# A change to a kernel

A Trainium2 kernel in Tile. Each change is traced through the code before it is run; then its result is given, and at the end why.

## The inputs

From the reference program:

~~~python
kernel_name = 'mk_gnn_resnorm_d1_gnn_r8_220b8f'
_drawn_inputs = setup_inputs
def setup_inputs(seed: int=0):
    np.random.seed(seed)
    _w = jnp.asarray
    def _rec_inputs():
        import jax
        import jax.numpy as jnp
        _gk = jax.random.key(seed)
        x = -0.0005121 + 1.001 * jax.random.normal(jax.random.fold_in(_gk, 1), (6250, 64), jnp.float32)
        _s = jax.random.randint(jax.random.fold_in(_gk, 2), (100000,), 0, 6250, jnp.int32)
        _d = jax.random.randint(jax.random.fold_in(_gk, 3), (100000,), 0, 6250, jnp.int32)
        _loop = jnp.arange(6250, dtype=jnp.int32)
        src = jnp.concatenate([_s, _d, _loop])
        dst = jnp.concatenate([_d, _s, _loop])
        _o = jnp.argsort(dst, stable=True)
        src = src[_o]
        dst = dst[_o]
        edge_attr_64 = -8.16379e-05 + 0.999858 * jax.random.normal(jax.random.fold_in(_gk, 11), (206250, 64), jnp.float32)
        return (x, src, dst, edge_attr_64)
    x, src, dst, edge_attr_64 = _rec_inputs()
    def _L0_gnn_setup():
        import jax, jax.numpy as jnp
        import numpy as np
        N = 6250
        EG = 200000
        IN = 64
        OUT = 64
        H = 4
        D = OUT // H
        key = jax.random.key(seed)
        ks = jax.random.split(key, 12)
        s = 1.0 / np.sqrt(IN)
        return {'x': jax.random.normal(ks[0], (N, IN), jnp.float32), 'edge_attr': jax.random.normal(ks[1], (EG, IN), jnp.float32), 'edge_index': jax.random.randint(ks[2], (2, EG), 0, N, jnp.int32), 'Wq': jax.random.uniform(ks[3], (OUT, IN), jnp.float32, -s, s), 'bq': jax.random.uniform(ks[4], (OUT,), jnp.float32, -s, s), 'Wk': jax.random.uniform(ks[5], (OUT, IN), jnp.float32, -s, s), 'bk': jax.random.uniform(ks[6], (OUT,), jnp.float32, -s, s), 'We': jax.random.uniform(ks[7], (OUT, IN), jnp.float32, -s, s), 'be': jax.random.uniform(ks[8], (OUT,), jnp.float32, -s, s), 'Wv': jax.random.uniform(ks[9], (OUT, IN), jnp.float32, -s, s), 'bv': jax.random.uniform(ks[10], (OUT,), jnp.float32, -s, s)}
    _L0_gnn_all = _L0_gnn_setup()
    _L0_gnn_in = {k: v for k, v in _L0_gnn_all.items() if k in ('Wq', 'bq', 'Wk', 'bk', 'We', 'be', 'Wv', 'bv')}
    del _L0_gnn_all
    return {'x': x, 'src': src, 'dst': dst, 'edge_attr_64': edge_attr_64, 'L0_gnn_Wq': _L0_gnn_in['Wq'], 'L0_gnn_bq': _L0_gnn_in['bq'], 'L0_gnn_Wk': _L0_gnn_in['Wk'], 'L0_gnn_bk': _L0_gnn_in['bk'], 'L0_gnn_We': _L0_gnn_in['We'], 'L0_gnn_be': _L0_gnn_in['be'], 'L0_gnn_Wv': _L0_gnn_in['Wv'], 'L0_gnn_bv': _L0_gnn_in['bv']}
def setup_inputs(seed=0):
    import zlib
    import numpy as np
    out = dict(_drawn_inputs(seed))
    spreads = {}
    factors = {'L0_gnn_bq': 2.919}
    for name, (base, spread) in spreads.items():
        noise = np.random.default_rng([zlib.crc32(name.encode()), seed]).standard_normal(out[name].shape)
        drawn = base * np.exp(spread * noise) if base else spread * noise
        out[name] = jnp.asarray(drawn.astype(out[name].dtype))
    for name, factor in factors.items():
        out[name] = (out[name] * factor).astype(out[name].dtype)
    return out
~~~

## The kernel

This version passes the check below.

~~~python
from contextlib import ExitStack
import concourse.bass as bass
import concourse.tile as tile
from concourse import mybir
from concourse._compat import with_exitstack
F32 = mybir.dt.float32
BF16 = mybir.dt.bfloat16
I32 = mybir.dt.int32
AF = mybir.ActivationFunctionType
OP = mybir.AluOpType
AX = mybir.AxisListType
P = 128
N = 6250
C = 64
H = 4
D = C // H
E = 206250
T = -(-E // P)
G = 8
NG = -(-T // G)
STEPS = [(g, 2) for g in range(0, NG - 8, 2)] + [(g, 1) for g in range(NG - 8, NG)]
NS = len(STEPS)
NR2 = 112
ONES = NS - 8
LG = 2
RG = 16
NB = 50
NR = P * NB
RING = 8
STEP = 31
SLACK = 27
BATCHES = 16, 32, 47
KEYS = 26 * 8
W = 42
CB = 10
KVB = 5
XG = 4
TB = 4
PAD = N
SPARE = N + 1
TABLES = 4
BIG = N // P
REST = N - BIG * P
def tiles_of(g):
    return min(G, T - g * G)
def tiles_in(s):
    return sum(tiles_of(g) for g in groups_of(s))
def groups_of(s):
    return range(STEPS[s][0], STEPS[s][0] + STEPS[s][1])
AHEAD = 3
BATCH = 4
FIRST = 2 * AHEAD + 1
LAST = (NG - FIRST + 1) // 4
CUTS = 0, 4, 7, 10, 13, 16, 19, 22, 25
MOST = 4
PIECES = (0, 1), (2, 3), (4, 5), (6, 7)
def place_of(g):
    s = max(s for s in range(NS) if STEPS[s][0] <= g)
    return s, (g - STEPS[s][0]) * G
def is_picked(g, j):
    return g % 2 == 1 and FIRST <= g < FIRST + 4 * LAST and j >= tiles_of(g) - 2
def about_where(g):
    return STEP * g + g // 32
def layer_norm(nc, pool, acc, p, b):
    mean = pool.tile([P, b], F32, name="mean")[:p]
    nc.vector.tensor_reduce(mean, acc, axis=AX.X, op=OP.add)
    nc.vector.tensor_scalar(mean, mean, 1.0 / C, None, op0=OP.mult)
    nc.vector.tensor_sub(acc, acc, mean[:, :, None].to_broadcast([p, b, C]))
    sq = pool.tile([P, b, C], F32, name="sq")[:p]
    nc.scalar.activation(sq, acc, AF.Square)
    var = pool.tile([P, b], F32, name="var")[:p]
    nc.vector.tensor_reduce(var, sq, axis=AX.X, op=OP.add)
    nc.vector.tensor_scalar(var, var, 1.0 / C, 1e-5, op0=OP.mult, op1=OP.add)
    nc.scalar.activation(var, var, AF.Sqrt)
    nc.vector.reciprocal(var, var)
    nc.vector.tensor_mul(acc, acc, var[:, :, None].to_broadcast([p, b, C]))
@with_exitstack
def tile_gnn(ctx: ExitStack, tc: tile.TileContext, x, xT, wT, bias, beT, weT, eT, src, src_rows, dst,
             dst_rows, out):
    nc = tc.nc
    consts = ctx.enter_context(tc.tile_pool(name="consts", bufs=1))
    dram = ctx.enter_context(tc.tile_pool(name="dram", bufs=1, space=bass.MemoryType.DRAM))
    ctx.enter_context(tc.manual_schedule())
    kv_tab = dram.tile([NR, 2 * C], F32, name="kv_tab")
    q3_tab = dram.tile([NR, 3 * C], BF16, name="q3_tab")
    key_tab = dram.tile([NR2, 2 * G * P], BF16, name="key_tab")
    kv_v = kv_tab.rearrange("(p b) c -> p b c", p=P)
    q3_v = q3_tab.rearrange("(p b) (i c) -> p b i c", p=P, i=3)
    src_i = consts.tile([P, T], I32, name="src_i")
    dst_i = consts.tile([P, T], I32, name="dst_i")
    kvs = [consts.tile([P, 2 * G, 2 * C], F32, name=f"kv{i}") for i in range(KVB)]
    def kv_of(g):
        s = max(s for s in range(NS) if STEPS[s][0] <= g)
        j = (g - STEPS[s][0]) * G
        return kvs[s % KVB][:, j:j + G, :]
    diff = consts.tile([P, P], I32, name="diff")
    nc.gpsimd.iota(diff, pattern=[[1, P]], base=0, channel_multiplier=-1)
    row_i = consts.tile([P, 1], I32, name="row_i")
    nc.gpsimd.iota(row_i, pattern=[[0, 1]], base=0, channel_multiplier=1)
    ident = consts.tile([P, P], F32, name="ident")
    ident_b = consts.tile([P, P], BF16, name="ident_b")
    row = consts.tile([P, 1], F32, name="row")
    row3 = consts.tile([P, 1], F32, name="row3")
    from_row = consts.tile([P, 1], F32, name="from_row")
    upper = consts.tile([P, 1], F32, name="upper")
    half_b = consts.tile([P, 1], BF16, name="half_b")
    row_b = consts.tile([P, 1], BF16, name="row_b")
    minus_row3 = consts.tile([P, 1], F32, name="minus_row3")
    one_p = consts.tile([P, 1], F32, name="one_p")
    ones_b = consts.tile([3, P], BF16, name="ones_b")
    key = consts.tile([P, T, 2], BF16, name="key")
    key_i = consts.tile([P, KEYS], I32, name="key_i")
    base = consts.tile([2, NR2], I32, name="base")
    above = consts.tile([P, 7, 32], F32, name="above")
    below = consts.tile([P, 7, 32], F32, name="below")
    n_wide = consts.tile([1, 1], I32, name="n_wide")
    we_sb = consts.tile([P, 2 * C], F32, name="we_sb")
    be_p = consts.tile([3, G, C], BF16, name="be_p")
    wkv = consts.tile([P, 2, 2 * C], F32, name="wkv")
    w2 = consts.tile([P, 2 * C], F32, name="w2")
    bkv_p = consts.tile([3, 2, 2 * C], BF16, name="bkv_p")
    parts = consts.tile([P, NB // 2, 3, 2, C], BF16, name="parts")
    be_col = consts.tile([P, 1], F32, name="be_col")
    acc = consts.tile([P, RING, C], F32, name="acc")
    loads = ctx.enter_context(tc.tile_pool(name="loads", bufs=4))
    windows = ctx.enter_context(tc.tile_pool(name="windows", bufs=8))
    B = BIG + 1
    y = consts.tile([P, B, C], F32, name="y")
    y_flat = y.rearrange("p b c -> p (b c)")
    early = y_flat.bitcast(BF16)
    early_to = [early[:3 * W, k * G * P:(k + 1) * G * P].rearrange("p (j e) -> p j e", j=G) for k in range(4)]
    early_from = early[:, 4 * G * P:4 * G * P + BATCH * P]
    early_odd = y_flat[:, 2 * G * P + BATCH * P // 2:][:, :BATCH * P].bitcast(I32)
    ET, QW, at = {}, {}, {}
    SRC, FROM, ODD, KB, TO = ({} for _ in range(5))
    def fetch_edges(q):
        lo, hi = q * LG * G // 2, min((q + 1) * LG * G, T) // 2
        et = loads.tile([P, LG * G // 2, P], F32, name="et")
        nc.sync.dma_start(et[:, :hi - lo, :], eT[:, lo:hi, :])
        for g in range(q * LG, min((q + 1) * LG, NG)):
            ET[g] = et[:, (g % LG) * G // 2:(g % LG + 1) * G // 2, :]
    def fetch_queries(g):
        if g % RG == 0:
            for i in range(2):
                _, vs = nc.values_load_multi_w_load_instructions(
                    base[i:i + 1, g // 2:(g + RG) // 2], engines=[mybir.EngineType.SP], min_val=0,
                    max_val=N, skip_runtime_bounds_check_because="the least of some destinations")
                for k, v in enumerate(vs):
                    at[g + 2 * k + i] = v
        QW[g] = windows.tile([3 * W, C], BF16, name="qw")
        nc.sync.dma_start(QW[g], q3_tab[bass.ds(at[g], W), :].rearrange("n (i c) -> (n i) c", i=3))
    def fetch_sources(m, pool):
        if m < LAST:
            SRC[m] = pool.tile([P, BATCH * P], I32, name="srcs")
            nc.sync.dma_start(SRC[m], src_rows[m:m + 1, :].to_broadcast([P, BATCH * P]))
    def sources(m, from_, odd):
        if m < LAST:
            FROM[m], ODD[m] = from_, odd
            nc.scalar.activation(FROM[m], SRC[m], AF.Identity, bias=from_row, scale=0.5)
            nc.vector.tensor_scalar(ODD[m], SRC.pop(m), 1, None, op0=OP.bitwise_and)
    def fetch_keys(g, pool):
        n = tiles_of(g) * P
        KB[g] = pool.tile([3 * W, G * P], BF16, name="kb", bufs=4)
        nc.sync.dma_start(KB[g][:, :n], key_tab[g // 2:g // 2 + 1, g % 2 * G * P:][:, :n]
                          .to_broadcast([3 * W, n]))
    def onehot_rows(g, to):
        n = tiles_of(g)
        TO[g] = to
        nc.scalar.activation(TO[g][:, :n, :],
                             KB.pop(g)[:, :n * P].rearrange("p (j e) -> p j e", j=n),
                             AF.Square, bias=minus_row3[:3 * W])
    def onehot_rows_rest(g):
        n = tiles_of(g)
        nc.scalar.activation(TO[g][:, :n, :], TO[g][:, :n, :], AF.Relu, bias=one_p[:3 * W],
                             scale=-1.0)
    def keys(t0):
        n = min(KEYS, T - t0)
        nc.vector.tensor_scalar(key_i[:, :n], dst_i[:, t0:t0 + n], P - 1, None, op0=OP.bitwise_and)
        nc.vector.tensor_copy(key[:, t0:t0 + n], key_i[:, :n, None].to_broadcast([P, n, 2]))
    with tc.tile_pool(name="nodes", bufs=1) as nodes, \
            tc.tile_pool(name="chunks", bufs=2) as chunks, \
            tc.tile_pool(name="npsum", bufs=4, space=bass.MemoryType.PSUM) as npsum:
        nc.vector.memset(acc, 0.0)
        about_i = nodes.tile([NG // 2, 2], I32, name="about_i")
        nc.gpsimd.iota(about_i, pattern=[[STEP, 2]], base=0, channel_multiplier=2 * STEP)
        from_i = nodes.tile([P, 7, 32], I32, name="from_i")
        nc.gpsimd.iota(from_i, pattern=[[32 * STEP + 1, 7], [STEP, 32]], base=P - SLACK,
                       channel_multiplier=0)
        over_i = nodes.tile([P, 6], I32, name="over_i")
        nc.gpsimd.iota(over_i, pattern=[[-16, 6]], base=-16, channel_multiplier=1)
        three_i = nodes.tile([P, W], I32, name="three_i")
        nc.gpsimd.iota(three_i, pattern=[[-3, W]], base=-3, channel_multiplier=1)
        src_x = nodes.tile([P, XG * G], I32, name="src_x")
        nc.scalar.dma_start(src_x, src[:, :XG * G])
        w_sb = nodes.tile([C + 1, 3 * C], F32, name="w_sb")
        nc.sync.dma_start(w_sb[:C, :], wT)
        nc.sync.dma_start(w_sb[C:C + 1, :], bias)
        tables = ExitStack()
        tab = tables.enter_context(tc.tile_pool(name="tables", bufs=1))
        xT_sb = tab.tile([C + 1, NR], F32, name="xT_sb")
        rows_i = tab.tile([NR2, 2, G * P], I32, name="rows_i")
        key_rows = tab.tile([NR2, 2, G * P], BF16, name="key_rows")
        for i in range(NB // CB):
            s = slice(i * CB * P, (i + 1) * CB * P)
            (nc.scalar, nc.sync)[i % 2].dma_start(xT_sb[:C, s], xT[:, s])
            nc.vector.memset(xT_sb[C:C + 1, s], 1.0)
            if i == 0:
                nc.vector.tensor_scalar(w_sb[:, :C], w_sb[:, :C], 1.0 / D ** 0.5, None, op0=OP.mult)
        nc.vector.memset(wkv, 0.0)
        for i in range(2):
            nc.sync.dma_start(wkv[i * C:(i + 1) * C, i, :], wT[:, :2 * C])
        bkv_all = nodes.tile([P, 2 * C], F32, name="bkv_all")
        nc.sync.dma_start(bkv_all, bias[:, :2 * C].to_broadcast([P, 2 * C]))
        bkv_sb = nodes.tile([3, 2 * C], F32, name="bkv_sb")
        nc.sync.dma_start(bkv_sb, bias[:, :2 * C].to_broadcast([3, 2 * C]))
        be_sb = nodes.tile([3, C], F32, name="be_sb")
        nc.sync.dma_start(be_sb, beT.to_broadcast([3, C]))
        for i in range(2):
            nc.sync.dma_start(be_col[i * C:(i + 1) * C, :], beT.rearrange("o c -> c o"))
        nc.vector.memset(we_sb, 0.0)
        nc.sync.dma_start(we_sb[:C, :C], weT)
        nc.sync.dma_start(we_sb[C:, C:], weT)
        x_rows = kvs[KVB - 1].rearrange("p t (u c) -> p (t u) c", u=2)
        XS = [x_rows[:, g * G:(g + 1) * G, :] for g in range(XG)]
        for g in range(XG):
            for j in range(G):
                nc.gpsimd.indirect_dma_start(
                    out=XS[g][:, j, :], out_offset=None, in_=x[:, :],
                    in_offset=bass.IndirectOffsetOnAxis(ap=src_x[:, g * G + j:g * G + j + 1], axis=0))
        nc.vector.tensor_scalar(ident, diff, 0.0, None, op0=OP.is_equal)
        nc.vector.tensor_copy(ident_b, ident)
        nc.vector.tensor_copy(row, row_i)
        about = nodes.tile([NG // 2, 2], F32, name="about")
        nc.vector.tensor_copy(about, about_i)
        over = nodes.tile([P, 6], F32, name="over")
        nc.vector.tensor_scalar(over, over_i, -0.5, None, op0=OP.is_gt)
        more32 = nodes.tile([P, 1], F32, name="more32")
        nc.vector.tensor_reduce(more32, over, axis=AX.X, op=OP.add)
        nc.vector.tensor_scalar(about, about, more32[:NG // 2], None, op0=OP.add)
        three = nodes.tile([P, W], F32, name="three")
        nc.vector.tensor_scalar(three, three_i, -0.5, None, op0=OP.is_gt)
        nc.vector.tensor_reduce(row3, three, axis=AX.X, op=OP.add)
        nc.vector.tensor_scalar(row3, row3, 3.0, None, op0=OP.mult)
        nc.vector.tensor_scalar(minus_row3, row3, -1.0, None, op0=OP.mult)
        nc.vector.tensor_scalar(from_row, row, -float(NB // 2), P + 0.75, op0=OP.mult, op1=OP.add)
        nc.vector.tensor_scalar(upper, row, C - 0.5, None, op0=OP.is_gt)
        nc.vector.tensor_copy(row_b, row_i)
        nc.vector.tensor_scalar(row_i, row_i, 1, None, op0=OP.arith_shift_right)
        nc.vector.tensor_scalar(half_b, row_i, P + 1.0, None, op0=OP.add)
        nc.vector.memset(one_p, 1.0)
        nc.vector.memset(ones_b, 1.0)
        def three_parts(out_, values, n, times):
            part = nodes.tile([3, n], BF16, name="part", bufs=2)
            mask = nodes.tile([3, 1], F32, name="mask", bufs=2)
            cut = nodes.tile([3, n], F32, name="cut", bufs=2)
            nc.vector.memset(cut, 0.0)
            for i in range(3):
                nc.vector.tensor_copy(part, values)
                nc.vector.tensor_scalar(mask, row[:3], float(i), None, op0=OP.is_equal)
                nc.vector.scalar_tensor_tensor(cut, part, mask, cut, op0=OP.mult, op1=OP.add)
                if i < 2:
                    nc.vector.tensor_sub(values, values, part)
            nc.vector.tensor_copy(out_, cut[:, None, :].to_broadcast([3, times, n]))
        def weights():
            nc.vector.tensor_scalar(wkv[:, :, :C], wkv[:, :, :C], 1.0 / D ** 0.5, None, op0=OP.mult)
            nc.vector.tensor_scalar(bkv_all[:, :C], bkv_all[:, :C], 1.0 / D ** 0.5, None, op0=OP.mult)
            nc.vector.tensor_add(w2, wkv[:, 0], wkv[:, 1])
            nc.vector.tensor_scalar(bkv_sb[:, :C], bkv_sb[:, :C], 1.0 / D ** 0.5, None, op0=OP.mult)
        most = nodes.tile([NR2, 2], F32, name="most")
        least = nodes.tile([NR2, 2], F32, name="least")
        def destinations():
            turned = npsum.tile([2, NR2], F32, name="ps")
            nc.tensor.transpose(turned, least, ident[:NR2, :NR2])
            nc.vector.tensor_copy(base, turned)
            nc.vector.tensor_sub(most, most, least)
            nc.vector.tensor_scalar(most, most, W - 0.5, None, op0=OP.is_gt)
            off = nodes.tile([NG // 2, 2], F32, name="off")
            nc.vector.tensor_sub(about, least[:NG // 2], about)
            nc.vector.tensor_scalar(off, about, SLACK + 0.5, None, op0=OP.is_gt)
            nc.vector.tensor_add(most[:NG // 2], most[:NG // 2], off)
            nc.vector.tensor_scalar(off, about, -SLACK - 0.5, None, op0=OP.is_lt)
            nc.vector.tensor_add(most[:NG // 2], most[:NG // 2], off)
            wide = nodes.tile([NR2, 1], F32, name="wide")
            nc.vector.tensor_reduce(wide, most, axis=AX.X, op=OP.add)
            one = nodes.tile([NR2, 1], F32, name="one")
            nc.vector.memset(one, 1.0)
            for i in range(2):
                nc.vector.tensor_scalar(key_rows[:, i], rows_i[:, i], least[:, i:i + 1], 3.0,
                                        op0=OP.subtract, op1=OP.mult)
            nc.sync.dma_start(key_tab, key_rows.rearrange("p i e -> p (i e)"))
            return wide, one
        def masks():
            nc.vector.tensor_scalar(from_i, from_i, P - 1, None, op0=OP.bitwise_and)
            from_f = nodes.tile([P, 7, 32], F32, name="from_f")
            nc.vector.tensor_copy(from_f, from_i)
            nc.vector.tensor_scalar(above, from_f, row, None, op0=OP.is_le)
            nc.vector.tensor_scalar(below, from_f, row, None, op0=OP.is_gt)
        q3 = nodes.tile([P, NB, 3, C], BF16, name="q3")
        late = []
        def rest_of_q():
            q, two = late.pop(0)
            nc.scalar.activation(q3[:, two, 1], q, AF.Copy)
            nc.vector.tensor_sub(q3[:, two, 2], q, q3[:, two, 1])
        for i in range(NB // CB):
            bs = slice(i * CB, (i + 1) * CB)
            kv_sb = chunks.tile([P, CB, 2 * C], F32, name="kv_sb")
            for b in range(0, CB, 2):
                two = slice(i * CB + b, i * CB + b + 2)
                ps = npsum.tile([P, 2, 3 * C], F32, name="ps")
                for u in range(2):
                    c0 = (i * CB + b + u) * P
                    nc.tensor.matmul(ps[:, u, :], xT_sb[:, c0:c0 + P], w_sb, start=True, stop=True)
                nc.scalar.activation(kv_sb[:, b:b + 2, :], ps[:, :, :2 * C], AF.Copy)
                q = ps[:, :, 2 * C:]
                nc.scalar.activation(q3[:, two, 0], q, AF.Copy)
                nc.vector.tensor_sub(q, q, q3[:, two, 0])
                late.append((q, two))
                if len(late) > 1:
                    rest_of_q()
                if i == 3 and b == 0:
                    nc.vector.tensor_reduce(most, rows_i, axis=AX.X, op=OP.max)
                if i == 3 and b == 6:
                    nc.vector.tensor_reduce(least, rows_i, axis=AX.X, op=OP.min)
            nc.sync.dma_start(kv_v[:, bs, :], kv_sb)
            if i == 0:
                nc.sync.dma_start(rows_i, dst_rows)
            if i == 2:
                nc.sync.dma_start(src_i, src)
                nc.sync.dma_start(dst_i, dst)
        rest_of_q()
        wide, one = destinations()
        pw = npsum.tile([1, 1], F32, name="ps")
        nc.tensor.matmul(pw, wide, one, start=True, stop=True)
        nc.vector.tensor_copy(n_wide, pw)
        tables.close()
        later = ExitStack()
        late_pool = later.enter_context(tc.tile_pool(name="later", bufs=1))
        x_nodes = late_pool.tile([P, NB, C], F32, name="x_nodes")
        nc.vector.memset(x_nodes[3 * P // 4:], 0.0)
        nc.sync.dma_start(q3_v, q3)
        for g in range(4):
            fetch_keys(g, late_pool)
        nc.sync.dma_start(x_nodes[:N // NB], x.rearrange("(p b) c -> p b c", b=NB))
        fetch_sources(0, late_pool)
        weights()
        for q in range(2):
            fetch_edges(q)
        for g in range(4):
            fetch_queries(g)
        for b in range(RING):
            nc.sync.dma_start(acc[:, b, :], x[b * P:(b + 1) * P, :])
        def x_turned(g, h):
            tp = npsum.tile([P, 2, P], F32, name="tp", bufs=2)
            for u in range(2):
                j = 4 * h + 2 * u
                nc.tensor.transpose(tp[:, u, :], XS[g][:, j:j + 2, :].rearrange("p j c -> p (j c)"),
                                    ident)
            xe = nodes.tile([P, 2, P], F32, name="xe", bufs=2)
            nc.scalar.activation(xe, tp, AF.Copy)
            return xe
        def first_kv(g, h, xe):
            pv = npsum.tile([P, 4, 2 * C], F32, name="pv", bufs=2)
            for u in range(2):
                nc.tensor.matmul(pv[:, 2 * u:2 * u + 2, :], xe[:, u, :], wkv, start=True, stop=True)
            nc.vector.tensor_add(kv_of(g)[:, 4 * h:4 * h + 4, :], pv,
                                 bkv_all[:, None, :].to_broadcast([P, 4, 2 * C]))
        def parts_of_x(i, part):
            us = slice(i * 5, (i + 1) * 5)
            xu = x_nodes.rearrange("p (u t) c -> p u t c", t=2)[:, us]
            if part == 2:
                nc.vector.tensor_sub(parts[:, us, 2], xu, parts[:, us, 1])
            else:
                nc.scalar.activation(parts[:, us, part], xu, AF.Copy)
                if part == 0:
                    nc.vector.tensor_sub(xu, xu, parts[:, us, 0])
        order = [(g, h) for g in range(XG) for h in range(2)]
        xe = x_turned(*order[0])
        for i, gh in enumerate(order):
            following = x_turned(*order[i + 1]) if i + 1 < len(order) else None
            first_kv(*gh, xe)
            xe = following
            if i % 2 == 0:
                onehot_rows(i // 2, early_to[i // 2])
                onehot_rows_rest(i // 2)
            if i == 1:
                sources(0, early_from, early_odd)
                keys(0)
            if i < 5:
                parts_of_x(i, 0)
            if 1 <= i < 6:
                parts_of_x(i - 1, 1)
            if 2 <= i < 7:
                parts_of_x(i - 2, 2)
        three_parts(be_p, be_sb, C, G)
        three_parts(bkv_p, bkv_sb, 2 * C, 2)
        masks()
        later.close()
    def edge_values(pe, et, n):
        nc.tensor.matmul(pe[:, :n, :], ones_b, be_p[:, :n, :], start=True, stop=False,
                         skip_group_check=True)
        for u in range(n // 2):
            nc.tensor.matmul(pe[:, 2 * u:2 * u + 2, :], et[:, u, :], we_sb, start=False,
                             stop=u == n // 2 - 1, skip_group_check=True)
    def gather_kv(g, j):
        t = g * G + j
        return nc.gpsimd.indirect_dma_start(
            out=kv_of(g)[:, j, :], out_offset=None, in_=kv_tab[:, :],
            in_offset=bass.IndirectOffsetOnAxis(ap=src_i[:, t:t + 1], axis=0))
    for g in range(XG, 2 * KVB):
        for j in range(G):
            if not is_picked(g, j):
                gather_kv(g, j)
    rv = nc.values_load(n_wide[0:1, 0:1], min_val=0, max_val=NR2 * 4)
    with tc.If(rv == 0) as branch:
        with tc.tile_pool(name="work", bufs=2) as work, \
                tc.tile_pool(name="accp", bufs=1) as accp, \
                tc.tile_pool(name="fixed", bufs=1, space=bass.MemoryType.PSUM) as fixed, \
                tc.tile_pool(name="psum", bufs=1, space=bass.MemoryType.PSUM) as psum:
            OH, OF, EB, TERM, MSG, SCORE, HOT = ({} for _ in range(7))
            still = fixed.tile([P, 4 * P], F32, name="still")
            col = still[:, :C].bitcast(BF16)
            block2 = still[:, C:C + NB].bitcast(BF16).rearrange("p (b c) -> p b c", c=2)
            nc.tensor.transpose(col, row_b[:, 0:1].to_broadcast([P, P]), ident_b)
            nc.tensor.transpose(still[:, C:C + NB].bitcast(BF16), half_b[:2 * NB].to_broadcast([2 * NB, P]),
                                ident_b[:2 * NB, :2 * NB])
            room = fixed.tile([P, 4 * P], F32, name="room")
            pa = room[:, :C]
            rooms = room[:, 4 * C:].rearrange("p (j c) -> p j c", j=2)
            px = [fixed.tile([P, 4 * P], F32, name=f"pick{k}") for k in range(2)]
            xs = [accp.tile([P, 4 * P], F32, name=f"x{k}") for k in range(2)]
            ee = fixed.tile([P, G // 2, P], F32, name="ee")
            qq = fixed.tile([P, G // 2, P], F32, name="qq")
            qe = [fixed.tile([P, G, C], F32, name=f"qe{k}") for k in range(2)]
            def pairs(ap):
                return ap.rearrange("p (a b) -> p a b", b=2)
            def from_odd():
                return (work.tile([P, BATCH * P], BF16, name="from"),
                        work.tile([P, BATCH * P], I32, name="odd"))
            def pieces(g):
                return [(g // 4, c) for c in PIECES[g % 4]] if 0 <= g < 4 * LAST else []
            def hots(m, c):
                lo, hi = CUTS[c], CUTS[c + 1]
                HOT[m, c] = work.tile([P, MOST, BATCH * P], BF16, name="hot", bufs=4)
                shape = [P, hi - lo, BATCH * P // 2, 2]
                nc.vector.tensor_tensor(
                    HOT[m, c][:, :hi - lo].rearrange("p b (a c) -> p b a c", c=2),
                    pairs(FROM[m])[:, None].to_broadcast(shape),
                    block2[:, lo:hi, None, :].to_broadcast(shape), op=OP.is_equal)
            def picks(todo):
                for mc in todo:
                    m, c = mc
                    for u in range(CUTS[c], CUTS[c + 1]):
                        for k in range(3):
                            product(px[m % 2], parts[:, u, k].rearrange("p t c -> p (t c)"),
                                             HOT[mc][:, u - CUTS[c], :], start=u == 0 and k == 0,
                                             stop=u == NB // 2 - 1 and k == 2)
                for mc in todo:
                    HOT.pop(mc)
            def picked(m):
                nc.vector.scalar_tensor_tensor(xs[m % 2], ODD.pop(m), upper, px[m % 2], op0=OP.is_equal,
                                               op1=OP.mult)
            def picked_kv(m, i):
                product(rooms, ones_b, bkv_p, start=True, stop=False, skip_group_check=True)
                for j in range(2):
                    product(rooms[:, j], xs[m % 2][:, (2 * i + j) * P:(2 * i + j + 1) * P], w2,
                                     start=False, stop=j == 1, skip_group_check=True)
            def place_kv(m, i):
                g = FIRST + 4 * m + 2 * i
                n = tiles_of(g)
                nc.scalar.activation(kv_of(g)[:, n - 2:n, :], rooms, AF.Copy)
            def lots(s):
                some = []
                for g in groups_of(s):
                    js = [j for j in range(tiles_of(g)) if not is_picked(g, j)]
                    some += [(g, js[:len(js) // 2]), (g, js[len(js) // 2:])]
                return some
            mark = []
            def product(*aps, **kw):
                mark.append(nc.tensor.matmul(*aps, **kw))
            def behind(ins, other):
                tc.add_manual_dep(ins.ins, other.ins.name, mybir.DependencyInfo(
                    mybir.DependencyClass.Sync, mybir.DependencyReason.DATA), reason="lots")
            def gather(lot):
                (g, js), after = lot
                for j in js:
                    ins = gather_kv(g, j)
                    if j == js[0]:
                        behind(ins, after)
            def edges(g):
                n = tiles_of(g) // 2
                product(ee[:, :n, :], we_sb, ET[g][:, :n, :], start=True, stop=True)
            def biased(g):
                n = tiles_of(g) // 2
                EB[g] = work.tile([P, G // 2, P], F32, name="eb")
                nc.scalar.activation(EB[g][:, :n], ee[:, :n], AF.Identity, bias=be_col)
            def queries(g):
                n = tiles_of(g)
                for u in range(2):
                    product(qq[u * C:(u + 1) * C, :n // 2, :], QW[g], TO[g][:, u:n:2, :],
                                     start=True, stop=True)
            def terms(g):
                n = tiles_of(g) // 2
                TERM[g] = work.tile([P, G // 2, P], F32, name="term")
                nc.vector.tensor_mul(TERM[g][:, :n], EB.pop(g)[:, :n], qq[:, :n])
            def turn(g):
                for u in range(tiles_of(g) // 2):
                    nc.tensor.transpose(qe[g % 2][:, 2 * u:2 * u + 2, :].rearrange("p j c -> p (j c)"),
                                        TERM[g][:, u, :], ident)
            def onehot_edges(s):
                n, t0 = tiles_in(s), STEPS[s][0] * G
                OH[s] = work.tile([P, 2 * G, P], BF16, name="of")
                shape = [P, n, P // 2, 2]
                nc.vector.tensor_tensor(OH[s].rearrange("p t (a c) -> p t a c", c=2)[:, :n],
                                        pairs(col)[:, None].to_broadcast(shape),
                                        key[:, t0:t0 + n, None, :].to_broadcast(shape),
                                        op=OP.is_equal)
            def products(g):
                n = tiles_of(g)
                prod = work.tile([P, G, C], F32, name="prod", bufs=1)
                nc.vector.tensor_mul(prod[:, :n, :], kv_of(g)[:, :n, :C], qe[g % 2][:, :n, :])
                SCORE[g] = work.tile([P, G, H], F32, name="score", bufs=3)
                score = SCORE[g][:, :n]
                nc.vector.tensor_reduce(score, prod[:, :n, :].rearrange("p g (h d) -> p g h d", h=H),
                                        axis=AX.X, op=OP.add)
                nc.vector.tensor_scalar(score, score, -5.0, 5.0, op0=OP.max, op1=OP.min)
            def weigh(g):
                score = SCORE[g][:, :tiles_of(g)]
                nc.scalar.activation(score, score, AF.Exp)
            def message(g):
                s, k = place_of(g)
                if k == 0:
                    MSG[s] = work.tile([P, 2 * G, C], F32, name="msg")
                n = tiles_of(g)
                nc.vector.tensor_mul(MSG[s][:, k:k + n, :].rearrange("p g (h d) -> p g h d", h=H),
                                     kv_of(g)[:, :n, C:].rearrange("p g (h d) -> p g h d", h=H),
                                     SCORE[g][:, :n, :, None].to_broadcast([P, n, H, D]))
            def widen(s):
                n = tiles_in(s)
                if s <= ONES:
                    OF[s] = work.tile([P, 2 * G, P], F32, name="off", bufs=1)
                else:
                    OF[s] = OF[ONES][:, (s - ONES) % 2 * G:][:, :G]
                nc.scalar.activation(OF[s][:, :n, :], OH.pop(s)[:, :n, :], AF.Copy)
            def pa_of(s):
                return {NS - 3: px[0][:, :C], NS - 2: px[1][:, :C]}.get(s, pa)
            def sums(s, between=None):
                n = tiles_in(s)
                for j in range(n):
                    if j == n // 2 and between is not None:
                        between.append(mark[-1])
                    product(pa_of(s), OF[s][:, j, :], MSG[s][:, j, :], start=j == 0, stop=j == n - 1,
                                     skip_group_check=True)
            def mask_of(mask, s):
                g = STEPS[s][0]
                return mask[:, g // 32, g % 32:g % 32 + 1]
            def first_row(s):
                return about_where(STEPS[s][0]) - SLACK
            def add(s):
                b = first_row(s) // P
                for k, mask in ((b, above), (b + 1, below)):
                    if 0 <= k < BIG + 1:
                        slot = acc[:, k % RING]
                        nc.vector.scalar_tensor_tensor(slot, pa_of(s), mask_of(mask, s), slot,
                                                       op0=OP.mult, op1=OP.add)
            stats = accp.tile([P, B, 2], F32, name="stats")
            rstd = accp.tile([P, B], F32, name="rstd")
            due = {b: min([s for s in range(NS) if first_row(s) >= (b + 1) * P] + [NS])
                   for b in range(B)}
            assert due[B - 3] <= NS - 4 and due[B - 2] < NS and first_row(NS - 1) // P == B - 1
            assert BATCHES[-1] == B - 2
            def close(b):
                slot = acc[:, b % RING]
                nc.vector.tensor_copy(y[:, b, :], slot)
                if b + RING < B:
                    n = P if b + RING < BIG else REST
                    nc.sync.dma_start(slot[:n], x[(b + RING) * P:(b + RING) * P + n, :])
            def spreads(b):
                six = work.tile([P, 6], F32, name="six")
                nc.vector.bn_stats(six, y[:, b, :])
                nc.vector.bn_aggr(stats[:, b, :], six)
            def roots(lo, hi):
                nc.vector.tensor_scalar(rstd[:, lo:hi], stats[:, lo:hi, 1], 1e-5, None, op0=OP.add)
                nc.scalar.activation(rstd[:, lo:hi], rstd[:, lo:hi], AF.Sqrt)
            def scales(lo, hi):
                nc.vector.reciprocal(rstd[:, lo:hi], rstd[:, lo:hi])
            def norm(b):
                nc.vector.tensor_scalar(y[:, b, :], y[:, b, :], stats[:, b, 0:1], rstd[:, b:b + 1],
                                        op0=OP.subtract, op1=OP.mult)
                n = P if b < BIG else REST
                nc.sync.dma_start(out[b * P:b * P + n, :], y[:n, b, :])
            def last_add(s):
                nc.vector.scalar_tensor_tensor(y[:, B - 1, :], pa, mask_of(above, s), y[:, B - 1, :],
                                               op0=OP.mult, op1=OP.add)
            closed, scaled, normed = 0, 0, 0
            step_of = {g: s for s in range(NS) for g in groups_of(s)}
            ends = {groups_of(s)[-1]: s for s in range(NS)}
            fetch_sources(1, work)
            for g in range(4, 6):
                fetch_keys(g, work)
            fetch_edges(2)
            for g in range(2):
                edges(g)
                biased(g)
                queries(g)
                terms(g)
            turn(0)
            edges(2)
            biased(2)
            for mc in pieces(0):
                hots(*mc)
            for g in range(NG + 1):
                now, before = g < NG, g > 0
                i, m = g % 4, g // 4
                todo, ahead = pieces(g), pieces(g + 1)
                first, second, third, going, where = None, None, None, [], []
                if now and g >= 2:
                    s = step_of[g]
                    going = lots(s + KVB - 1) if s + KVB - 1 < NS else []
                    if g == groups_of(s)[0]:
                        going = going[:2]
                        first, second = going or (None, None)
                    else:
                        going = going[2:]
                        second, third = going or (None, None)
                if g % LG == 0 and g + 3 * LG < NG:
                    fetch_edges(g // LG + 3)
                if i == 0 and m:
                    fetch_sources(m + 1, work)
                if g + 4 < NG:
                    fetch_queries(g + 4)
                if g + 6 < NG:
                    fetch_keys(g + 6, work)
                done = ends.get(g - 3)
                if NG - 2 <= g < NG:
                    message(g - 1)
                if g == NG - 1:
                    add(NS - 4)
                    add(NS - 3)
                if now:
                    products(g)
                for mc in ahead[:1]:
                    hots(*mc)
                if done is not None and g < NG - 1:
                    add(done)
                if i == 0 and 0 < m <= LAST:
                    picked(m - 1)
                if first is not None:
                    where.append(mark[-1])
                if g + 3 < NG:
                    edges(g + 3)
                if i in (1, 3) and 4 <= g < 4 * LAST + 4:
                    picked_kv(m - 1, i // 2)
                picks(todo)
                if second is not None:
                    where.append(mark[-1])
                if g + 1 < NG:
                    turn(g + 1)
                if g + 2 < NG:
                    queries(g + 2)
                if g - 2 in ends and g < NG - 1:
                    sums(ends[g - 2], third and where)
                if g == NG - 2:
                    sums(NS - 3)
                if g == NG - 1:
                    sums(NS - 2)
                if i in (0, 2) and 6 <= g < 4 * LAST + 6:
                    place_kv((g - 6) // 4, (g - 6) % 4 // 2)
                if g + 4 < NG:
                    onehot_rows(g + 4, work.tile([3 * W, G, P], BF16, name="to", bufs=4))
                    onehot_rows_rest(g + 4)
                if NG - 3 <= g < NG:
                    widen(ends[g])
                if now:
                    weigh(g)
                else:
                    add(NS - 2)
                if g - 1 in ends and g - 1 < NG - 3:
                    widen(ends[g - 1])
                if g + 3 < NG:
                    biased(g + 3)
                if i == 2 and g < 4 * LAST:
                    sources(m + 1, *from_odd())
                if before and not NG - 2 <= g < NG:
                    message(g - 1)
                for lot in zip(going, where):
                    gather(lot)
                for h in ([g] if g < NG - 3 else []) + ([g + 1] if NG - 4 <= g < NG - 1 else []):
                    if h not in ends:
                        continue
                    s = ends[h]
                    t0 = STEPS[s][0] * G
                    for t in range(t0, t0 + tiles_in(s)):
                        if t and t % KEYS == 0:
                            keys(t)
                    onehot_edges(s)
                for mc in ahead[1:]:
                    hots(*mc)
                if g + 2 < NG:
                    terms(g + 2)
                if done is not None:
                    while closed < B - 2 and due[closed] <= done + 1:
                        close(closed)
                        spreads(closed)
                        closed += 1
                    if closed in BATCHES and closed > scaled:
                        roots(scaled, closed)
                        scales(scaled, closed)
                        scaled = closed
                    for _ in range(3):
                        if normed < scaled:
                            norm(normed)
                            normed += 1
            sums(NS - 1)
            close(B - 2)
            spreads(B - 2)
            assert normed == B - 2
            roots(B - 2, B - 1)
            close(B - 1)
            last_add(NS - 1)
            spreads(B - 1)
            roots(B - 1, B)
            scales(B - 2, B - 1)
            norm(B - 2)
            scales(B - 1, B)
            norm(B - 1)
    with branch.Else():
        sums = [dram.tile([NR, C], F32, name=f"sums{i}") for i in range(TABLES)]
        with tc.tile_pool(name="gconsts", bufs=1) as gc, \
                tc.tile_pool(name="gloads", bufs=3) as loads, \
                tc.tile_pool(name="ggath", bufs=3) as gath, \
                tc.tile_pool(name="gwork", bufs=1) as work, \
                tc.tile_pool(name="gpsum", bufs=2, space=bass.MemoryType.PSUM) as psum:
            zeros = gc.tile([P, CB * C], F32, name="zeros")
            nc.vector.memset(zeros, 0.0)
            for s in sums:
                for i in range(0, NB, CB):
                    nc.scalar.dma_start(s.rearrange("(p n) c -> p (n c)", p=P)[:, i * C:(i + CB) * C],
                                        zeros)
            q_tab = dram.tile([NR, C], F32, name="q_tab")
            q_sb = gc.tile([P, NB, C], F32, name="q_sb")
            parts = gc.tile([P, NB, 3, C], BF16, name="parts")
            nc.sync.dma_start(parts, q3_v)
            nc.vector.tensor_add(q_sb, parts[:, :, 1], parts[:, :, 2])
            nc.vector.tensor_add(q_sb, q_sb, parts[:, :, 0])
            nc.sync.dma_start(q_tab.rearrange("(p b) c -> p b c", p=P), q_sb)
            upto = gc.tile([P, P], F32, name="upto")
            nc.vector.tensor_scalar(upto, diff, 0.0, None, op0=OP.is_le)
            spare = gc.tile([P, 1], F32, name="spare")
            nc.vector.tensor_scalar(spare, row, float(SPARE), None, op0=OP.add)
            dst_f = gc.tile([P, T], F32, name="dst_f")
            nc.vector.tensor_copy(dst_f, dst_i)
            dst_s = gc.tile([P, T], F32, name="dst_s")
            nc.vector.tensor_scalar(dst_s, dst_f, spare, None, op0=OP.subtract)
            ET, Q, AGG, IDX = {}, {}, {}, {}
            def load(g):
                n = tiles_of(g) // 2
                ET[g] = loads.tile([P, G // 2, P], F32, name="get")
                nc.sync.dma_start(ET[g][:, :n, :], eT[:, g * G // 2:g * G // 2 + n, :])
            def gather(g, j):
                if j == 0:
                    Q[g] = gath.tile([P, G, C], F32, name="gq")
                t = g * G + j
                if g >= 2 * KVB or is_picked(g, j):
                    gather_kv(g, j)
                nc.gpsimd.indirect_dma_start(
                    out=Q[g][:, j, :], out_offset=None, in_=q_tab[:, :],
                    in_offset=bass.IndirectOffsetOnAxis(ap=dst_i[:, t:t + 1], axis=0))
            def scatter(g, j):
                nc.gpsimd.indirect_dma_start(
                    out=sums[(g * G + j) % TABLES][:, :],
                    out_offset=bass.IndirectOffsetOnAxis(ap=IDX[g][:, j:j + 1], axis=0),
                    in_=AGG[g][:, j, :], in_offset=None, compute_op=OP.add)
            def compute(g):
                n = tiles_of(g)
                t0 = g * G
                same = work.tile([P, G, P], F32, name="same")
                count = work.tile([P, G], F32, name="count")
                for b in range(n // 4):
                    pb = psum.tile([P, 4, P], F32, name="gpb")
                    for i in range(4):
                        t = t0 + 4 * b + i
                        nc.tensor.transpose(pb[:, i, :], dst_f[:, t:t + 1].to_broadcast([P, P]), ident)
                    for i in range(4):
                        j = 4 * b + i
                        nc.vector.scalar_tensor_tensor(
                            same[:, j, :], pb[:, i, :], dst_f[:, t0 + j:t0 + j + 1], upto,
                            op0=OP.is_equal, op1=OP.mult, accum_out=count[:, j:j + 1])
                rows = work.tile([P, G], F32, name="rows")
                nc.vector.scalar_tensor_tensor(rows[:, :n], count[:, :n], 1.0, dst_s[:, t0:t0 + n],
                                               op0=OP.is_equal, op1=OP.mult)
                IDX[g] = work.tile([P, G], I32, name="idx", bufs=3)
                nc.vector.tensor_scalar(IDX[g][:, :n], rows[:, :n], spare, None, op0=OP.add)
                pe = psum.tile([P, G, C], F32, name="gpe")
                edge_values(pe, ET[g], n)
                prod = work.tile([P, G, C], F32, name="gprod")
                nc.vector.tensor_mul(prod[:, :n, :], kv_of(g)[:, :n, :C], Q[g][:, :n, :])
                nc.vector.tensor_mul(prod[:, :n, :], prod[:, :n, :], pe[:, :n, :])
                score = work.tile([P, G, H], F32, name="gscore")
                nc.vector.tensor_reduce(score[:, :n, :],
                                        prod[:, :n, :].rearrange("p g (h d) -> p g h d", h=H),
                                        axis=AX.X, op=OP.add)
                nc.vector.tensor_scalar(score[:, :n, :], score[:, :n, :], -5.0, 5.0,
                                        op0=OP.max, op1=OP.min)
                nc.scalar.activation(score[:, :n, :], score[:, :n, :], AF.Exp)
                AGG[g] = work.tile([P, G, C], F32, name="agg", bufs=2)
                msg = work.tile([P, G, C], F32, name="gmsg")
                nc.vector.tensor_mul(msg[:, :n, :].rearrange("p g (h d) -> p g h d", h=H),
                                     kv_of(g)[:, :n, C:].rearrange("p g (h d) -> p g h d", h=H),
                                     score[:, :n, :, None].to_broadcast([P, n, H, D]))
                pa = psum.tile([P, G, C], F32, name="gpa")
                for j in range(n):
                    nc.tensor.matmul(pa[:, j, :], same[:, j, :], msg[:, j, :], start=True, stop=True)
                nc.scalar.activation(AGG[g][:, :n, :], pa[:, :n, :], AF.Copy)
            for g in range(2):
                load(g)
                for j in range(tiles_of(g)):
                    gather(g, j)
            for g in range(NG + 1):
                if g + 2 < NG:
                    load(g + 2)
                if g < NG:
                    compute(g)
                for j in range(G):
                    if g + 2 < NG and j < tiles_of(g + 2):
                        gather(g + 2, j)
                    if g and j < tiles_of(g - 1):
                        scatter(g - 1, j)
        with tc.tile_pool(name="last", bufs=1) as last:
            B = BIG + 1
            def both(move, side, ap):
                move(side[:, :BIG, :], ap[:P * BIG, :].rearrange("(p n) c -> p n c", p=P))
                move(side[:REST, BIG, :], ap[P * BIG:N, :])
            acc = last.tile([P, B, C], F32, name="gacc")
            nc.vector.memset(acc[:, BIG, :], 0.0)
            both(nc.sync.dma_start, acc, x)
            for i, s in enumerate(sums):
                part = last.tile([P, B, C], F32, name="part", bufs=2)
                nc.vector.memset(part[:, BIG, :], 0.0)
                both((nc.sync, nc.scalar)[i % 2].dma_start, part, s)
                nc.vector.tensor_add(acc, acc, part)
            layer_norm(nc, last, acc, P, B)
            nc.sync.dma_start(out[:P * BIG, :].rearrange("(p n) c -> p n c", p=P), acc[:, :BIG, :])
            nc.sync.dma_start(out[P * BIG:N, :], acc[:REST, BIG, :])
def kernel(x, src, dst, edge_attr_64, L0_gnn_Wq, L0_gnn_bq, L0_gnn_Wk, L0_gnn_bk,
           L0_gnn_We, L0_gnn_be, L0_gnn_Wv, L0_gnn_bv):
    import numpy as np
    import concourse.bacc as bacc
    from concourse.bass_utils import run_bass_kernel_spmd
    def padded(a, n, value=0):
        a = np.asarray(a)
        return np.concatenate([a, np.full((n - a.shape[0], *a.shape[1:]), value, a.dtype)])
    def whole(a):
        return np.ascontiguousarray(np.asarray(a))
    x = whole(x)
    edges = padded(edge_attr_64, P * T).reshape(T // 2, 2, P, C)
    arrays = {
        "in_x": x,
        "in_xT": whole(padded(x, NR).reshape(P, NB, C).transpose(2, 1, 0)).reshape(C, NR),
        "in_wT": whole(np.concatenate([np.asarray(w).T for w in (L0_gnn_Wk, L0_gnn_Wv, L0_gnn_Wq)], 1)),
        "in_bias": np.concatenate([np.asarray(b) for b in (L0_gnn_bk, L0_gnn_bv, L0_gnn_bq)])[None],
        "in_be": whole(L0_gnn_be)[None],
        "in_weT": whole(np.asarray(L0_gnn_We).T),
        "in_eT": whole(edges.transpose(1, 3, 0, 2)).reshape(P, T // 2, P),
        "in_src": whole(padded(src, P * T).reshape(T, P).T),
        "in_src_rows": padded(src, P * T).reshape(T, P)[
            [g * G + tiles_of(g) - 2 + j for g in range(FIRST, FIRST + 4 * LAST, 2) for j in range(2)]]
            .reshape(LAST, BATCH * P),
        "in_dst": whole(padded(dst, P * T, PAD).reshape(T, P).T),
        "in_dst_rows": padded(dst, NR2 * 2 * G * P, PAD).reshape(NR2, 2, G * P),
    }
    nc = bacc.Bacc("TRN2", target_bir_lowering=False, num_devices=1)
    args = [nc.dram_tensor(n, a.shape, mybir.dt.from_np(a.dtype), kind="ExternalInput").ap()
            for n, a in arrays.items()]
    args.append(nc.dram_tensor("out", (N, C), F32, kind="ExternalOutput").ap())
    with tile.TileContext(nc) as tc:
        tile_gnn(tc, *args)
    return run_bass_kernel_spmd(nc, [arrays], core_ids=[0]).results[0]["out"]
~~~

## The check

Each version is built for the chip and then run in the instruction-level simulator with its race detector on. The run must end, and the outputs must be finite and agree with the reference within bounds. A version can fail by a data race, a semaphore race, a deadlock, NaN or inf, wrong values, a read of memory that it has not written, or a refusal by the build. The simulator fills memory that was never written with NaN and refuses most reads of bytes that still belong to an earlier tile. Tile gives a tile its slot at its first write; tiles of one tag take their slots in the order in which the code first writes them, while other ready work may be reordered; a deadlock over slots is found when the kernel is built.

## Change 1, to the kernel above

~~~diff
--- before.py
+++ after.py
@@ -536,10 +536,10 @@
                                      SCORE[g][:, :n, :, None].to_broadcast([P, n, H, D]))
             def widen(s):
                 n = tiles_in(s)
-                if s <= ONES:
-                    OF[s] = work.tile([P, 2 * G, P], F32, name="off", bufs=1)
+                if s <= ONES or (s - ONES) % 2 == 0:
+                    OF[s] = work.tile([P, 2 * G, P], F32, name="off")
                 else:
-                    OF[s] = OF[ONES][:, (s - ONES) % 2 * G:][:, :G]
+                    OF[s] = OF[s - 1][:, G:]
                 nc.scalar.activation(OF[s][:, :n, :], OH.pop(s)[:, :n, :], AF.Copy)
             def pa_of(s):
                 return {NS - 3: px[0][:, :C], NS - 2: px[1][:, :C]}.get(s, pa)
@@ -631,13 +631,16 @@
                 if g + 6 < NG:
                     fetch_keys(g + 6, work)
                 done = ends.get(g - 3)
-                if NG - 2 <= g < NG:
+                if g == NG - 3:
                     message(g - 1)
+                if now:
+                    products(g)
+                if NG - 3 <= g < NG:
+                    weigh(g)
+                    message(g)
                 if g == NG - 1:
                     add(NS - 4)
                     add(NS - 3)
-                if now:
-                    products(g)
                 for mc in ahead[:1]:
                     hots(*mc)
                 if done is not None and g < NG - 1:
@@ -659,28 +662,24 @@
                     queries(g + 2)
                 if g - 2 in ends and g < NG - 1:
                     sums(ends[g - 2], third and where)
-                if g == NG - 2:
-                    sums(NS - 3)
-                if g == NG - 1:
-                    sums(NS - 2)
+                if g in (NG - 2, NG - 1):
+                    sums(ends[g - 1])
                 if i in (0, 2) and 6 <= g < 4 * LAST + 6:
                     place_kv((g - 6) // 4, (g - 6) % 4 // 2)
                 if g + 4 < NG:
                     onehot_rows(g + 4, work.tile([3 * W, G, P], BF16, name="to", bufs=4))
                     onehot_rows_rest(g + 4)
-                if NG - 3 <= g < NG:
-                    widen(ends[g])
-                if now:
+                if g < NG - 3:
                     weigh(g)
-                else:
+                if g == NG:
                     add(NS - 2)
-                if g - 1 in ends and g - 1 < NG - 3:
+                if g - 1 in ends and g - 1 < NG - 4:
                     widen(ends[g - 1])
                 if g + 3 < NG:
                     biased(g + 3)
                 if i == 2 and g < 4 * LAST:
                     sources(m + 1, *from_odd())
-                if before and not NG - 2 <= g < NG:
+                if 0 < g < NG - 3:
                     message(g - 1)
                 for lot in zip(going, where):
                     gather(lot)
@@ -693,6 +692,8 @@
                         if t and t % KEYS == 0:
                             keys(t)
                     onehot_edges(s)
+                    if h >= NG - 4:
+                        widen(s)
                 for mc in ahead[1:]:
                     hots(*mc)
                 if g + 2 < NG:
~~~

### Trace

1. The diff, in order.
- `widen`: tag "off" loses `bufs=1`, so it takes the `work` default of 2. A new tile is made for every step up to ONES and every second step after; the others use `OF[s - 1][:, G:]`.
- Top of the loop: `message(g - 1)` only at g == NG-3; `products(g)` moves up; for the last three groups `weigh(g)` and `message(g)` follow it at once. The two late `add` calls now come behind these. Tags "prod", "score", "msg".
- `sums(NS - 3)` and `sums(NS - 2)` become `sums(ends[g - 1])`. PSUM px[0], px[1].
- The late `widen(ends[g])` goes; `weigh` is limited to g < NG-3; `add(NS - 2)` is at g == NG; the ordinary `widen` stops at g-1 < NG-4; the end-of-trip `message` is limited to 0 < g < NG-3.
- After `onehot_edges(s)`: `widen(s)` for h >= NG-4. Tags "of", "off".

2. Constants. T = 1612, NG = 202, tiles_of(201) = 4. There are 97 double steps (g 0..193) and 8 single ones, so NS = 105 and ONES = 97; g = 194..201 are steps 97..104.

3. Is every step still widened once, before its sums? The ordinary line covers g-1 up to 197, so step 100 at g = 198. The h list gives 198 and 199 at g = 198, 200 at g = 199, 201 at g = 200, so steps 101, 102, 103, 104. Sums run for 99 at g = 198, 100 at 199, 101 and 102 at 200, 103 at 201, and 104 after the loop. Each widen comes earlier in the code.

4. Does `OF[s - 1][:, G:]` name a whole tile? New tiles come at 97, 99, 101 and 103; 98, 100, 102 and 104 take the half [P, 8, P] of the tile just before. Only `[:, :n]` with n at most 8 is written and read, so no unwritten byte of either half is used.

5. Are "off" slots free in time, with two? OF[101] (widened at g = 198) needs OF[97], whose last reader is `sums(98)` at g = 197. OF[103] (g = 199) needs OF[99], last read by `sums(100)`, written higher in the same trip on TensorE. For double steps, `OF[s]` needs `sums(s-2)`, earlier than in the bufs=1 form. Tag "of" also holds: each of OH[101..104] is consumed right after it is written.

6. Space grows by 8192 bytes per partition. Consts, padded to 32: three of 6464 are 19392; kvs 40960; diff and ident 1024; ident_b and ones_b 512; small columns (row_i, eight others, be_col, n_wide) 352; key_i 832; base 448; above and below 1792; we_sb, w2, bkv_p 1536; be_p and wkv 2048; parts 19200; acc 2048; y 12544: total 102688. loads 16384, windows 1024. work: from 2048, odd 4096, hot 16384, eb 4096, term 4096, of 8192, prod 2048, score 384, msg 8192, off 16384, six 64, srcs 4096, kb 8192, to 8192: total 86464. accp 4736. The sum is 211296. The Trainium skill's SBUF page gives about 208 KiB usable, so about 1,500 bytes remain. It fits.

7. Is each message made once, after its weigh? message(0..197) runs at g = 1..198, message(198) at the top of 199, and message(199), (200), (201) in their own trips. weigh(198) is in trip 198; the last three weighs sit directly before their messages. Values and count agree.

8. Are the "msg" slots free at those new places? `MSG[s] = work.tile([P, 2 * G, C], F32, name="msg")` has two slots and each single step makes one tile.
- g = 198: message(197) writes MSG[100]; `sums(99)`, the last reader of MSG[99], is in the same trip.
- g = 199, top: message(198) writes MSG[101] in the slot of MSG[99]; its reader `sums(99)` came in trip 198.
- g = 199, next: message(199) writes MSG[102]. The slots hold MSG[100] and MSG[101]. It needs MSG[100] released, that is `sums(100)`.

`sums(100)` is `sums(ends[g - 2])` at g = 199, below this message in the same trip. In the old code message(199) was at the top of trip 200, after it.

9. Can `sums(100)` run while message(199) waits? Its operands OF[100] and MSG[100] are ready. Its output is `pa`, since `pa_of` redirects only 102 and 103. `sums(99)` left its total in `pa`, read by `add(99)`: at g = 199, done = ends[196] = 99. The matmul with start=True must wait for that read. `add(done)` is a VectorE instruction and now stands after `message(g)` in code.

So on VectorE: message(199), then add(99). message(199) waits for TensorE's sums(100); sums(100) waits for add(99); add(99) is behind message(199). The Trainium skill's TensorE page makes VectorE's queue strict FIFO, so nothing passes the waiting multiply. That is a closed cycle.

10. Could the order on VectorE be changed before the queue? Ready work may be reordered in general, and add(99) has no data need of message(199), so a free scheduler could lift it. But the kernel calls `ctx.enter_context(tc.manual_schedule())`, whose body is not printed; its name says that the written order is kept. For the loop tags whose slots were counted here (off, of, msg), the old code put each release above the write that needs it.

11. The same shape recurs at g = 200: message(200) writes MSG[103], needs MSG[101] freed by sums(101), which needs `pa` read by add(100), all below it. At g = 201 MSG[104] needs sums(102) of trip 200, into px[0], so that one is free.

12. Remaining places. add(101) and add(102) at g = 201 read `pa` and px[0], written in trip 200; nothing rewrites `pa` until `sums(104)` after the loop. px banks are idle, since pieces end at g = 195. `SCORE` has three slots and SCORE[199] needs message(196), two trips back. These hold.

13. Weighing: arithmetic, coverage and space hold; the fault is a wait cycle over the two "msg" slots at g = 199, fixed by the written order. It would be met at build. What could avert it is a scheduler that moves add(99) ahead of message(199) in spite of the manual mode. The forecast is a deadlock.

Verdict before the run: it deadlocks (chance of passing: 22 in 100).

### Result

The version deadlocked.

~~~text
DeadlockException: Deadlock detected!
Tile msg_18332 (needed by I-18333, InstTensorTensor from kernel.py::534) is waiting for a slot of tag 'msg' (without tag= or offset=, a tile's tag is its name) of pool 'work' (bufs=2); all of that tag's slots are held by msg_18307, msg_18324.
If the tiles on a line above must be live at the same time, raise bufs= for their tag or give some of them another tag.
  line 876, in kernel: with tile.TileContext(nc) as tc:
~~~

## Trying a fix

Step 9 found this cycle: msg_18332 is likely MSG[102] at g = 199, with msg_18307 and msg_18324 as MSG[100] and MSG[101]. A third buffer needs 4096 bytes against step 6's about 1,500, so single steps should share tile halves, which also cures step 11.

~~~diff
--- before.py
+++ after.py
@@ -529,6 +529,8 @@
             def message(g):
                 s, k = place_of(g)
-                if k == 0:
+                if k == 0 and (s <= ONES or (s - ONES) % 2 == 0):
                     MSG[s] = work.tile([P, 2 * G, C], F32, name="msg")
+                elif k == 0:
+                    MSG[s] = MSG[s - 1][:, G:]
                 n = tiles_of(g)
                 nc.vector.tensor_mul(MSG[s][:, k:k + n, :].rearrange("p g (h d) -> p g h d", h=H),
~~~

Tiles now come at steps 97, 99, 101 and 103. MSG[101] needs sums(98), from g = 197; message(199) takes its free half. MSG[103] at g = 200 needs sums(100), from g = 199; message(201) takes a half. No slot wait points below its own message, and no space is added. The halves are disjoint, as with OF. The remaining risk is a hidden fault in the moved widen calls or the tight SBUF total. Chance of passing: 88 in 100.

The patched version passed the check.

The run shows that the four shared tiles remove the wait, and that the moved `widen` and `message` calls pass the simulator; the patched version was not run on a chip. It cures the fault and gives up no part of the change: two slots now hold four single steps, and no wait is added. The same sharing covers step 11's g = 200.

## Why change 1 failed

The rule: with all slots of a tag held, a new tile's first write waits for the last use of an older tile, and neither that use nor anything it waits for may depend on the write or, under a manual schedule, stand behind it on the write's own engine. It follows from the deadlock message and the written order, which the manual schedule keeps. The original kernel was protected by placing this message one trip later, below both the sums and the add.

On a chip. The build stops while the instructions are being ordered, so no program exists and nothing reaches a chip.

The trace in hindsight. The forecast of a deadlock was right. Steps 8 and 9 decided it, and they hold.

Step 10 rested on the name of `manual_schedule`, whose body is not printed. The deadlock bears out that `add(99)` was not lifted ahead of the waiting multiply. Step 11's second cycle, at g = 200, was not reached by any run. The patched version does not have it, since `MSG[103]` now takes the slot of the tile that held steps 99 and 100. That version also builds and passes, in line with steps 3 to 6 on coverage, "off" slots and space.

To carry over. When a change moves a tile's first write earlier, or the use that frees its slot later, under a manual schedule, find that use and everything it waits for. If any of it, such as the read that empties an accumulator, stands later on the writer's own engine or depends on the write, the order is a cycle.
